# A change to a kernel

A Trainium2 kernel in raw Bass. Each change is traced through the code before it is run; then its result is given, and at the end why.

## The inputs

From the reference program:

~~~python
kernel_name = 'mk_seq_preln_d1_jaxref_r8_8495e8'
~~~

The reference program's inputs, by name, type and shape:

~~~text
L0_attn_x: float32 [4, 1024, 256]
L0_attn_z: float32 [4, 256, 256]
L0_attn_W_bc: float32 [128, 256]
L0_attn_W_dt: float32 [256, 64]
L0_attn_b_dt: float32 [256]
L0_attn_A_log: float32 [256, 32]
L0_attn_D_param: float32 [256]
L0_ffn_conv_w: float32 [256, 2]
L0_ffn_Wq: float32 [256, 128]
L0_ffn_Wk: float32 [256, 128]
L0_ffn_Wv: float32 [256, 256]
L0_ffn_Wg: float32 [256, 256]
L0_ffn_router_w: float32 [16, 16, 2]
L0_ffn_Wout: float32 [256, 256]
~~~

## The kernel

This version passes the check below. Parts that the changes do not touch are left out, as marked.

~~~python
import math
from contextlib import ExitStack
import concourse.bass as bass
from concourse import mybir
F32 = mybir.dt.float32
BF16 = mybir.dt.bfloat16
ALU = mybir.AluOpType
ACT = mybir.ActivationFunctionType
AX = mybir.AxisListType
B, L, D, N, R = 4, 1024, 256, 32, 64
P = 128
EPS = 1e-5
LT = L // P
EARLY = 2
CT = 4
TC = 32
TS = 16
CHUNKS = L // TC
SUBS = TC // TS
# ... lines 20 to 23 left out
GROUPS = 4
GD = D // GROUPS
DQ, DG = 4, D // 4
UNIT_DG = 4
UNITS = DG // UNIT_DG
STEPS = SUBS * GROUPS
UNITS_PER_STEP = UNITS // STEPS
TERMS = 6
# ... lines 32 to 38 stand in the diff
DU_SIDE = TC // 4 * DU_ROW
BANK = 512
H, HK, HV = 16, 8, 16
DK = H * HK
TURNS = 4
COL_V, COL_K = 0, D
COL_DIFF = COL_K + TURNS * DK
COL_Q = COL_DIFF + H
COL_G = COL_Q + DK
WCOLS = COL_G + D
ROPE_BASE = 10000.0
def sub(t, p0, n, off, *dims, pstep=1):
    a = t[p0:p0 + 1]
    return bass.AP(a.tensor, a.offset + off, [[a.ap[0][0] * pstep, n], *[list(d) for d in dims]])
def dram(t, off, *dims):
    return bass.AP(t.tensor, off, [list(d) for d in dims])
def build(nc, x, W_bc, W_dt, b_dt, A_log, D_param, conv_w, Wq, Wk, Wv, Wg, router_w, Wout, out):
    ctx = ExitStack()
    with ctx:
        def sb(name, shape, dt=F32):
            return ctx.enter_context(nc.sbuf_tensor(name, shape, dt))
        def sem(name):
# ... lines 61 to 67 stand in the diff
        base_d = scratch("base", [B, L, D], F32)
        y_d = scratch("y", [4, CHUNKS * 32, TP, D], F32)
# ... lines 70 to 76 left out
        STATE_AT = (3 * HALF_CHUNK, 4 * HALF_CHUNK)
        def decay_at(k, s):
            return DECAY_AT[1][k] if s else DECAY_AT[0]
        delta_mov = [sb(f"delta_mov{k}", [P, DQ * TC * DG], BF16) for k in range(2)]
# ... lines 81 to 92 left out
        w_bcT = sb("w_bcT", [P, 4 * N])
        d_bc = sb("d_bc", [P, D])
        small = sb("small", [P, 1074])
        psum = ctx.enter_context(nc.psum_tensor("psum", [P, 8 * BANK], F32))
        def bank(i, n=1):
            return psum[:, i * BANK:(i + n) * BANK]
        names = """own_made pads_zeroed a_sta_zeroed c_sta_zeroed wv_sum wv_mean
# ... lines 100 to 106 stand in the diff
            rd_ready wvT_psum wvT_ready wvd_psum wvd_ready tables_ready f_turned f_turn
            f_x1 f_stats f_aggr f_veps f_rstd f_shift
# ... lines 109 to 111 left out
        S = {n: sem(n) for n in names}
        FIRST = {n: i + 1 for i, n in enumerate("delta du dhi dres dmid dlo uhi_short uhi ures umid_short umid ulo".split())}
        x_loaded = [sem(f"x_loaded{k}") for k in range(2)]
        base_stored = [sem(f"base_stored{k}") for k in range(2)]
        md_loaded = [sem(f"md_loaded{k}") for k in range(2)]
# ... lines 117 to 119 left out
        NEW = 1
        x_t = [slot(8), slot(20)]
        xn = [slot(16), slot(23)]
        xnT = [slot(19), slot(22)]
# ... lines 124 to 129 left out
        dparts = [[half_slot(18, 0), half_slot(18, 1), half_slot(11, 1)],
                  [half_slot(25, 0), half_slot(25, 1), half_slot(22, 1)]]
        uparts = [[slot(19), slot(17), slot(16)], [slot(24), slot(25), slot(21)]]
# ... lines 133 to 136 left out
        bparts = [t[:, 2 * P:8 * P].bitcast(BF16) for t in b_set]
# ... lines 138 to 151 left out
        a_parts = slot(14)[0:DG, 128:320].bitcast(BF16)
# ... lines 153 to 335 left out
        def routing_columns(pe):
# ... lines 337 to 346 left out
            for h in range(2):
                for a in range(2):
                    mm = nc.tensor.matmul(bank(5)[:, h * H:(h + 1) * H], wvT[:, (a * 2 + h) * P:(a * 2 + h + 1) * P],
# ... lines 350 to 353 left out
        def phase_f_pe(pe):
# ... lines 355 to 365 left out
            def project(lt, b, at, col, n):
                for h in range(2):
                    xc = fxcT[lt % 2][:, (h * B + b) * P:(h * B + b + 1) * P]
                    mm = nc.tensor.matmul(psum[:, at:at + n], xc, w_all[:, h * WCOLS + col:h * WCOLS + col + n],
                                          start=(h == 0), stop=(h == 1))
                return mm
            def queries(lt):
# ... lines 373 to 379 left out
                for b in range(B):
                    mm = project(lt, b, 4 * BANK + (B - 1 - b) * DK, COL_Q, DK)
# ... lines 382 to 394 left out
            def gates_01(lt):
                pe.wait_ge(S["f_qk_prod"], B * lt + 2)
                pe.wait_ge(S["f_df"], 2 * lt + 1)
                for b in (0, 1):
                    mm = project(lt, b, 4 * BANK + (1 - b) * D, COL_G, D)
# ... lines 400 to 456 left out
        def phase_f_act(act):
# ... lines 458 to 518 left out
            for i in range(-1, LT + 2):
                main, ahead, done = 0 <= i < LT, i + 1 < LT, 0 <= i - 2
# ... lines 521 to 539 left out
        def phase_f_dve(dve):
# ... lines 541 to 598 left out
            def count(lt, m):
                n, o = (B - m) * H, PAIR_OFF[m]
                dve.wait_ge(S["f_eq"], 3 * lt + min(m + 1, 3))
                if m > 1:
                    dve.wait_ge(S["f_cnt"], 3 * lt + m - 1)
                V.tensor_tensor(fcnt[:, 0:n], feq[:, 0:n] if m == 1 else fcnt[:, 0:n], feq[:, o:o + n], ALU.add)\
                    .then_inc(S["f_cnt"], 1)
# ... lines 606 to 687 left out
            for i in range(-2, LT + 1):
                main, last = 0 <= i < LT, 0 <= i - 1
# ... lines 690 to 765 left out
        def tiles(eng, body):
            body(0, True, True, True, False)
            with eng.Fori(1, LT - EARLY) as it:
                body(it, False, True, True, False)
# ... lines 770 to 785 stand in the diff
        def settle(eng):
            eng.wait_ge(S["weights_loaded"], 16 * 5)
        def b_blocks(k, s):
# ... lines 789 to 797 stand in the diff
                sp_.dma_start(x_t[k].rearrange("p (b d) -> p b d", b=B),
                              dram(x, p * (P * D), (D, P), (L * D, B), (1, D))).then_inc(x_loaded[k], 16)
# ... lines 800 to 803 left out
            sp_.dma_start(a_log_n.rearrange("p (q n) -> p q n", q=DQ),
                          dram(A_log, 0, (N, DG), (DG * N, DQ), (1, N))).then_inc(S["weights_loaded"], 16)
            sp_.dma_start(d_bc[:, :], dram(D_param, 0, (0, P), (1, D))).then_inc(S["weights_loaded"], 16)
            sp_.dma_start(bdt, dram(b_dt, 0, (1, P), (P, 2)), allow_slow_non_contiguous=True)\
                .then_inc(S["weights_loaded"], 16)
            load_x(1, 1)
# ... lines 810 to 816 stand in the diff
            for b in range(B):
                sp_.dma_start(sub(a_sta, b, DQ * TERMS, b * N, (P, DG), (1, N), pstep=B),
                              dram(a_terms_d, 0, (DG * N, DQ * TERMS), (N, DG), (1, N)))\
                   .then_inc(S["a_sta_loaded"], 16)
            def store_base(p, k):
                settle(sp_)
                sp_.wait_ge(S["base_ready"], p + 1)
                sp_.dma_start(dram(base_d, p * (P * D), (D, P), (L * D, B), (1, D)),
                              x_t[k].rearrange("p (b d) -> p b d", b=B)).then_inc(base_stored[k], 16)
            def store_b(p, k, done):
                settle(sp_)
                sp_.wait_ge(S["blo_ready"], p + 1)
                for s in range(TERMS):
# ... lines 830 to 855 stand in the diff
                    sp_.dma_start(sub(du_mov[k], j * QROWS, QROWS, j // 2 * DU_SIDE, (DU_ROW, TC // 4), (1, DU_ROW)),
                                  dram(du_terms_d, j * DU_ROW + shift_by + c * (TC * DU_ROW),
                                       (L * DU_ROW, QROWS), (4 * DU_ROW, TC // 4), (1, DU_ROW)))\
                        .then_inc(mu_loaded[k], 16)
            def load_b(c, k):
                for j in range(4):
# ... lines 862 to 883 stand in the diff
                settle(sp_)
                sp_.wait_ge(S["y_evac"], c + 1)
                sp_.dma_start(dram(y_d, c * (32 * YROW), (CHUNKS * 32 * YROW, 4), (YROW, 32), (1, YROW)),
                              y_rows[:, :]).then_inc(S["y_stored"], 16)
            def m_tile(lt, first, early, late, last):
                p = lt + 1
                for kk in range(CT):
                    c, k = CT * lt + kk, kk % 2
                    if early and kk == 0:
                        settle(sp_)
# ... lines 894 to 904 stand in the diff
                    if last and kk == 2:
                        settle(sp_)
                        sp_.wait_ge(S["args_ready"], (c + 1) * UNITS)
                        load_f_weights(sp_)
                    if last and kk == 3:
                        settle(sp_)
                        sp_.wait_ge(S["b_ready"], c * STEPS)
                        settle(sp_)
                        sp_.wait_ge(S["y_stored"], 16 * 2 * CT)
                        f_load(sp_, 0, 0)
# ... lines 915 to 939 stand in the diff
            phase_f_sync(sp_)
        @block.gpsimd
        def _(pool):
# ... lines 943 to 949 left out
            pool.affine_select(out=own_batch[:, :], in_=own_batch[:, :], compare_op=ALU.is_ge, fill=0.0,
                               base=0, pattern=[[-N, B]], channel_multiplier=1).then_inc(S["own_made"], 1)
            pool.wait_ge(S["own_made"], 2)
            pool.affine_select(out=own_batch[:, :], in_=own_batch[:, :], compare_op=ALU.is_ge, fill=0.0,
                               base=N - 1, pattern=[[N, B]], channel_multiplier=-1).then_inc(S["own_made"], 1)
# ... lines 955 to 972 left out
            def b_low(p, k):
                pool.wait_ge(S["bmid_ready"], p + 1)
                pool.tensor_tensor(b_blocks(k, 2), by_batch(bf[k]), b_blocks(k, 1), ALU.subtract)\
                    .then_inc(S["blo_ready"], 1)
# ... lines 977 to 981 left out
            pool.memset(du_mov[0][:, :].bitcast(F32), 0.0).then_inc(S["du0_zeroed"], 1)
# ... lines 983 to 988 left out
            pool.wait_ge(S["first_parts"], FIRST["ulo"])
# ... lines 990 to 995 left out
            def early_piece(p, n, first):
# ... lines 997 to 1005 left out
                    base_product(p, NEW, xn[NEW])
# ... lines 1007 to 1013 stand in the diff
                    pool.tensor_tensor(delta[NEW], delta[NEW], sp[NEW], ALU.add).then_inc(S["delta_ready"], 1)
# ... lines 1015 to 1022 stand in the diff
                    pool.tensor_tensor(delta[NEW], delta[NEW], dparts[NEW][0], ALU.subtract).then_inc(S["dres_ready"], 1)
                if n == 13:
# ... lines 1025 to 1030 stand in the diff
                if n == 18:
                    pool.wait_ge(S["u_short"], 2 * p)
                    pool.tensor_tensor(du[NEW], du[NEW], u_short[NEW], ALU.subtract).then_inc(S["ulo_ready"], 1)
            def contraction_columns(c, k, kk, first, lt):
                if not (first and kk < 2):
                    pool.wait_ge(S["contract_done"], 2 * c - 2)
                if kk == 0:
                    pool.wait_ge(S["c_ready"], lt + 1)
# ... lines 1039 to 1045 left out
            def m_tile(lt, first, early, late, last):
                for kk in range(CT):
                    c, k = CT * lt + kk, kk % 2
                    start = first and kk == 0
                    for s in range(SUBS):
                        for g in range(GROUPS):
                            G = c * STEPS + s * GROUPS + g
                            unfed = start and s == 0
                            if s == 0:
                                pool.wait_ge(S["exp_done"], c * UNITS + (g + 1) * (UNITS // GROUPS))
# ... lines 1056 to 1058 left out
                            at = decay_at(k, s) + g * GD * TS
                            seg = arena[:, at:at + GD * TS].rearrange("p (d t) -> p d t", t=TS)
                            at = STATE_AT[1 - s] + g * GD * TS
# ... lines 1062 to 1089 left out
        def _(pe):
# ... lines 1091 to 1096 left out
            for h in range(2):
                nc.tensor.transpose(bank(6)[0:R, 256 + h * P:256 + (h + 1) * P],
                                    w_dt_n[:, h * R:(h + 1) * R], ident[:, :])
                last = nc.tensor.transpose(bank(6)[:, h * P:(h + 1) * P], w_bc_n[:, h * P:(h + 1) * P], ident[:, :])
            last.then_inc(S["wT_psum"], 1)
            pe.wait_ge(S["wT_ready"], 1)
            for h in range(2):
                mm = nc.tensor.matmul(bank(7)[:, h * D:(h + 1) * D], w_bc_n[0:R, h * P:(h + 1) * P],
                                      w_dtT, start=True, stop=True)
            mm.then_inc(S["weff_psum"], 1)
            spare(4, 3)
            def xn_transposes(k, h, at):
                for b in range(B):
                    tr = nc.tensor.transpose(bank(at)[:, b * P:(b + 1) * P], xn[k][:, b * D + h * P:b * D + (h + 1) * P],
                                             ident[:, :])
                tr.then_inc(S["xnT_psum"], 1)
# ... lines 1113 to 1125 stand in the diff
                for b in range(2):
                    for h in range(2):
                        o = h * BANK + (2 * r + b) * P
                        tr = nc.tensor.transpose(bank(at)[:, b * D + h * P:b * D + (h + 1) * P], duT[k][:, o:o + P],
                                                 ident[:, :])
                tr.then_inc(S["duT_psum"], 1)
            def first_z(k, half, at):
                z_mul(k, half, at, 0)
                z_mul(k, half, at, 1).then_inc(S["z_psum"], 1)
# ... lines 1135 to 1137 left out
            pe.wait_ge(S["weff_ready"], 1)
            pe.wait_ge(S["xnT_ready"], 2)
# ... lines 1140 to 1146 stand in the diff
            pe.wait_ge(S["ct_ready"], 1)
            c_transpose(0, 1, 0)
            spare(4, 6)
            pe.wait_ge(S["first_parts"], FIRST["du"])
            pe.wait_ge(S["z_taken"], 2)
# ... lines 1152 to 1156 left out
            pe.wait_ge(S["bhi_ready"], 1)
            pe.wait_ge(S["z_taken"], 4)
# ... lines 1159 to 1165 stand in the diff
                if started:
                    pe.wait_ge(S["exp_done"], c * UNITS + u - 1)
                for i in range(UNIT_DG):
                    dg = u * UNIT_DG + i
                    mm = nc.tensor.matmul(
# ... lines 1171 to 1173 left out
                mm.then_inc(S["args_ready"], 1)
                return mm
            def contract(k, s, sets):
                for r in sets:
                    for j in range(4):
                        pi = SETS * s + r
                        mm = nc.tensor.matmul(
                            psum[32 * j:32 * j + 32, 6 * BANK:6 * BANK + TP * D],
                            c_sta[k][:, (pi * 4 + j) * 32:(pi * 4 + j + 1) * 32],
# ... lines 1183 to 1196 stand in the diff
                        pe.wait_ge(S["bhi_ready"], p + 1)
                        pe.wait_ge(S["du_ready"], p)
                    else:
                        pe.wait_ge(S["duT_taken"], 2 * p + 1)
                    du_transposes(NEW, r, 7)
            def early_piece(p, n):
                if n == 20:
                    pe.wait_ge(S["duT_taken"], 2 * p)
# ... lines 1205 to 1209 left out
                if n in (24, 26, 28, 30):
# ... lines 1211 to 1213 left out
                    if half == 1 and h == 0:
                        pe.wait_ge(S["z_taken"], 2 * p + 1)
                    mm = z_mul(NEW, half, 7, h)
                    if h == 1:
                        mm.then_inc(S["z_psum"], 1)
            pe.wait_ge(md_loaded[0], 16 * MD_LOADS)
            for u in range(FIRST_UNITS):
                mm = decay_args(0, 0, u, u >= 2)
            pe.wait_ge(S["duT_taken"], 2)
            pe.wait_ge(S["bhi_ready"], 1)
            pe.wait_ge(S["c_ready"], 1)
            def m_tile(lt, first, early, late, last):
                for kk in range(CT):
# ... lines 1227 to 1229 left out
                    for s in range(SUBS):
                        for g in range(GROUPS):
                            step = s * GROUPS + g
# ... lines 1233 to 1236 left out
                            for half in range(2):
                                for tg in (1, 2, 3, 0):
                                    d0 = g * GD + half * (GD // 2)
                                    o = (pair_bank + half) * BANK + 4 * tg
                                    mm = nc.tensor.matmul(
# ... lines 1242 to 1246 left out
                            for half in range(2):
                                mm = nc.tensor.matmul(
# ... lines 1249 to 1251 left out
                            mm.then_inc(S["b_ready"], 1)
                            if not (start and s == 0):
# ... lines 1254 to 1260 left out
                                if g % 2 == 1:
                                    mm = contract(pk, ps, [g // 2])
                                if g == 3:
# ... lines 1264 to 1273 stand in the diff
                                if ahead and u == 0:
                                    pe.wait_ge(md_loaded[1 - k], 16 * MD_LOADS * (2 * lt + (kk + 1) // 2 + 1))
                                mm = decay_args(c + ahead, (k + ahead) % 2, u, True)
# ... lines 1277 to 1280 left out
            pe.wait_ge(S["scan_done"], CHUNKS * STEPS)
# ... lines 1282 to 1284 left out
        def _(act):
# ... lines 1286 to 1289 left out
            nc.scalar.copy(w_bcT[:, :].rearrange("p (h n) -> p h n", h=2),
                           sub(psum, 0, P, 6 * BANK + R, (P, 2), (1, 2 * N))).then_inc(S["wT_ready"], 1)
# ... lines 1292 to 1316 left out
            def take_cb(p, k, at):
                act.wait_ge(S["bc_psum"], p + 1)
                nc.scalar.copy(ct[k], bank(at)[:, P:2 * P]).then_inc(S["ct_ready"], 1)
                nc.scalar.copy(bf[k], bank(at)[:, 0:P])
                nc.scalar.copy(b_blocks(k, 0), by_batch(bank(at)[:, 0:P])).then_inc(S["bhi_ready"], 1)
            def take_c(p, at, o):
                act.wait_ge(S["cT_psum"], p + 1)
                nc.scalar.copy(c_cur[:, :], bank(at)[:, o:o + P]).then_inc(S["c_ready"], 1)
            def b_middle(p, k):
                act.wait_ge(S["bres_ready"], p + 1)
                nc.scalar.copy(b_blocks(k, 1), by_batch(bf[k])).then_inc(S["bmid_ready"], 1)
            def take_du(p, k, r, at):
                act.wait_ge(S["duT_psum"], 2 * p + r + 1)
                nc.scalar.copy(du[k][:, r * BANK:(r + 1) * BANK].rearrange("p (b d q) -> p b d q", b=2, q=DQ),
                               sub(psum, 0, P, at * BANK, (D, 2), (1, DG), (DG, DQ))).then_inc(S["duT_taken"], 1)
# ... lines 1332 to 1344 left out
                take_du(0, 0, r, 2 + r)
            b_middle(0, 0)
# ... lines 1347 to 1364 stand in the diff
                    sub(arena, 0, P, u * 16 * TS, (TS, 16), (decay_at(k, 1), SUBS), (1, TS)),
                    sub(psum, 0, P, (4 + u % 2) * BANK, (TC, 16), (TS, SUBS), (1, TS)), ACT.Exp)\
                    .then_inc(S["exp_done"], 1)
# ... lines 1368 to 1391 stand in the diff
                if n == 9:
# ... lines 1393 to 1398 stand in the diff
                    nc.scalar.copy(u_short[NEW], du[NEW]).then_inc(S["u_short"], 1)
                if n == 12:
                    act.wait_ge(S["u_short"], 2 * p - 1)
                    act.wait_ge(S["dlo_ready"], p)
                    nc.scalar.copy(uparts[NEW][0], u_short[NEW]).then_inc(S["uhi_ready"], 1)
                if n == 14:
                    act.wait_ge(S["ures_ready"], p)
                    act.wait_ge(S["uhi_ready"], p)
                    nc.scalar.copy(u_short[NEW], du[NEW]).then_inc(S["u_short"], 1)
# ... lines 1408 to 1414 stand in the diff
                    normalise(p, 0)
                if n == 15:
                    normalise(p, 1)
                if n == 20:
                    act.wait_ge(S["umid_ready"], p - 1)
                    act.wait_ge(S["ulo_ready"], p - 1)
                    take_xnT(p, NEW, 0, 7)
                if n == 22:
                    act.wait_ge(S["d_stored"], 16 * D_STORES * (p - 1))
# ... lines 1424 to 1430 stand in the diff
            for u in range(FIRST_UNITS):
                exps(0, 0, u)
            def first_homes_free(u):
                if u == 0:
                    act.wait_ge(base_stored[0], 16)
                if u == 8:
# ... lines 1437 to 1443 stand in the diff
                    start = first and kk == 0
                    for step in range(STEPS):
                        if step == 4 and not start:
                            act.wait_ge(S["contract_done"], 2 * c)
                            if not first or kk > 1:
                                act.wait_ge(S["y_stored"], 16 * (c - 1))
                            y_copy()
                        for ahead, u in units_at(first, kk, step):
                            if ahead and last and kk == 3:
                                continue
                            if ahead and u % (UNITS // GROUPS) == 0:
                                act.wait_ge(S["scan_done"], c * STEPS + u // (UNITS // GROUPS) + 1)
# ... lines 1456 to 1467 stand in the diff
            act.wait_ge(S["y_stored"], 16 * (CHUNKS - 1))
            y_copy()
            phase_f_act(act)
        @block.vector
        def _(dve):
            def zero(t):
                nc.vector.memset(t[:, :].bitcast(F32), 0.0).then_inc(S["zeros_ready"], 1)
# ... lines 1475 to 1510 left out
                nc.vector.tensor_copy(parts[0], t).then_inc(S["first_parts"], 1)
                dve.wait_ge(S["first_parts"], FIRST[high])
                nc.vector.tensor_tensor(t, t, parts[0], ALU.subtract).then_inc(S["first_parts"], 1)
                dve.wait_ge(S["first_parts"], FIRST[rest])
                nc.vector.tensor_copy(parts[1], t).then_inc(S["first_parts"], 1)
                dve.wait_ge(S["first_parts"], FIRST[middle])
                nc.vector.tensor_tensor(parts[2], t, parts[1], ALU.subtract).then_inc(S["first_parts"], 1)
            def made(high):
# ... lines 1519 to 1527 left out
            hi, mid, lo = dparts[0]
            dve.wait_ge(S["sp_ln"], 1)
            nc.vector.tensor_tensor(delta[0], delta[0], sp[0], ALU.add).then_inc(S["first_parts"], 1)
            made("delta")
            nc.vector.tensor_tensor(duT[0], delta[0], xnT[0], ALU.mult).then_inc(S["first_parts"], 1)
            nc.vector.tensor_copy(hi, delta[0]).then_inc(S["first_parts"], 1)
            made("dhi")
            nc.vector.tensor_tensor(delta[0], delta[0], hi, ALU.subtract).then_inc(S["first_parts"], 1)
            made("dres")
            nc.vector.tensor_copy(mid, delta[0]).then_inc(S["first_parts"], 1)
            made("dmid")
            dve.wait_ge(S["duT_psum"], 2)
            nc.vector.tensor_tensor(lo, delta[0], mid, ALU.subtract).then_inc(S["first_parts"], 1)
            hi, mid, lo = uparts[0]
            dve.wait_ge(S["duT_taken"], 2)
            dve.wait_ge(S["bc_psum"], 1)
            nc.vector.tensor_copy(u_short[0], du[0]).then_inc(S["first_parts"], 1)
            made("uhi_short")
            nc.vector.tensor_copy(hi, u_short[0]).then_inc(S["first_parts"], 1)
            nc.vector.tensor_tensor(du[0], du[0], u_short[0], ALU.subtract).then_inc(S["first_parts"], 1)
            made("ures")
            nc.vector.tensor_copy(u_short[0], du[0]).then_inc(S["first_parts"], 1)
            made("umid_short")
            nc.vector.tensor_copy(mid, u_short[0]).then_inc(S["first_parts"], 1)
            nc.vector.tensor_tensor(lo, du[0], u_short[0], ALU.subtract).then_inc(S["first_parts"], 1)
# ... lines 1553 to 1566 left out
            dve.wait_ge(S["a_stored"], 16 * TERMS)
            dve.wait_ge(S["weff_ready"], 1)
            dve.wait_ge(S["base_ready"], 2)
            def m_tile(lt, first, early, late, last):
                for kk in range(CT):
                    c, k = CT * lt + kk, kk % 2
                    for s in range(SUBS):
                        for g in range(GROUPS):
                            step = s * GROUPS + g
                            G = c * STEPS + step
                            dve.wait_ge(S["decay_reset"], G + 1)
                            dve.wait_ge(S["b_ready"], G + 1)
# ... lines 1579 to 1585 stand in the diff
                            nc.vector.tensor_tensor_scan(
                                arena[:, STATE_AT[s] + o:STATE_AT[s] + o + GD * TS],
                                arena[:, decay_at(k, s) + o:decay_at(k, s) + o + GD * TS],
                                psum[:, 2 * (step % 2) * BANK:(2 * (step % 2) + 2) * BANK], 0.0,
# ... lines 1590 to 1610 left out
~~~

## The check

Each version is built for the chip and then run in the instruction-level simulator with its race detector on. The run must end, and the outputs must be finite and agree with the reference within bounds. A version can fail by a data race, a semaphore race, a deadlock, NaN or inf, wrong values, a read of memory that it has not written, or a refusal by the build. The simulator fills memory that was never written with NaN and refuses most reads of bytes that still belong to an earlier tile.

## Change 1, to the kernel above

~~~diff
--- before.py
+++ after.py
@@ -32,7 +32,8 @@
 PARTS = 3
 MOVING_PART = (0, 1, 2, 0, 1, 0)
 STATION_PART = (0, 0, 0, 1, 1, 2)
-RUNS = ((0, 3), (3, 2), (5, 1))
+D_ENTRIES = (0, 1, 0, 2)
+A_STATION = (0, 0, 1, 1, 2, 0)
 ROWS = DQ * TERMS * B
 QROWS = TERMS * B
 DU_ROW = 2 * D
@@ -61,7 +62,7 @@
             return ctx.enter_context(nc.semaphore(name))
         def scratch(name, shape, dt):
             return nc.dram_tensor(name, shape, dt).ap()
-        delta_terms_d = scratch("delta_terms", [LT, PARTS, B, CT, D, TC], BF16)
+        delta_terms_d = scratch("delta_terms", [LT, len(D_ENTRIES), B, CT, D, TC], BF16)
         du_terms_d = scratch("du_terms", [TERMS, B, L, DU_ROW], BF16)
         b_terms_d = scratch("b_terms", [TERMS, B, L, P], BF16)
         a_terms_d = scratch("a_terms", [DQ, TERMS, DG, N], BF16)
@@ -100,7 +101,7 @@
             wv_centred weights_loaded ident_zeroed ident_ready zeros_ready du0_zeroed du1_zeroed wT_psum wT_ready weff_psum weff_ready
             a_exp a_split a_stored a_sta_loaded stats_done var_done veps_ready rstd_ready shift_ready
             first_xn xn_ready xnT_psum xnT_ready z_psum z_abs z_taken bc_psum ct_ready cT_psum c_ready sp_exp sp_ln
-            first_parts d0_stored b0_stored u0_stored b_stored d_stored u_stored
+            first_parts d0_first b0_first u0_first d0_stored b0_stored u0_stored b_stored d_stored uhi_stored u_stored
             delta_ready du_ready dhi_ready dres_ready dmid_ready dlo_ready duT_psum duT_taken u_short uhi_ready ures_ready umid_ready
             ulo_ready bhi_ready bres_ready bmid_ready blo_ready xd_ready base_ready half_ready args_ready exp_done
             b_ready carry_ready decay_reset scan_done contract_done cpad_ready y_evac y_stored fw_loaded
@@ -770,16 +771,12 @@
             body(LT - EARLY, False, False, True, False)
             body(LT - 1, False, False, False, True)
         AHEAD = 2
-        FIRST_UNITS = UNITS // GROUPS
+        FIRST_UNITS = 3 * UNITS // GROUPS
         def units_at(first, kk, step):
-            if first and kk == 0 and step < GROUPS - 1:
-                return [(0, (step + 1) * FIRST_UNITS + i) for i in range(FIRST_UNITS)]
-            if first and kk == 0 and step == GROUPS - 1:
-                return [(1, i) for i in range(2 * UNITS_PER_STEP)]
-            if kk == 0 and step < AHEAD:
-                return []
-            if kk == CT - 1 and step >= AHEAD:
-                edges = (0, 3, 6, 9, 12, 14, UNITS)
+            if first and kk == 0 and step < AHEAD:
+                return [(0, u) for u in range(FIRST_UNITS, UNITS)] if step == 0 else []
+            if kk == 0 and step >= AHEAD:
+                edges = (0, 2, 2, 4, 6, 9, 12)
                 return [(1, u) for u in range(edges[step - AHEAD], edges[step - AHEAD + 1])]
             at = (step - AHEAD) % STEPS * UNITS_PER_STEP
             return [(int(step >= AHEAD), at + i) for i in range(UNITS_PER_STEP)]
@@ -789,9 +786,12 @@
             return sub(bparts[k], 0, P, s * B * P, (P + N, B), (1, N))
         def by_batch(t):
             return t.rearrange("p (b n) -> p b n", b=B)
-        MD_LOADS = DQ * len(RUNS)
+        MD_LOADS = DQ
         MU_LOADS = 8
-        D_STORES = 2 * PARTS
+        D_STORES = 2 * len(D_ENTRIES)
+        D_LATER = D_STORES * (CT - 1)
+        HI_TERMS = MOVING_PART.count(0)
+        MIDLO_TERMS = TERMS - HI_TERMS
         @block.sync
         def _(sp_):
             def load_x(p, k):
@@ -810,7 +810,7 @@
             sp_.wait_ge(S["a_split"], 5)
             for s in range(TERMS):
                 sp_.dma_start(dram(a_terms_d, s * DG * N, (N, DG), (TERMS * DG * N, DQ), (1, N)),
-                              a_parts.rearrange("p (s q n) -> p s q n", s=3, q=DQ)[:, STATION_PART[s]])\
+                              a_parts.rearrange("p (s q n) -> p s q n", s=3, q=DQ)[:, A_STATION[s]])\
                    .then_inc(S["a_stored"], 16)
             sp_.wait_ge(S["a_stored"], 16 * TERMS)
             sp_.wait_ge(S["a_sta_zeroed"], 1)
@@ -830,26 +830,32 @@
                     part = bparts[k][:, STATION_PART[s] * B * P:(STATION_PART[s] + 1) * B * P]
                     sp_.dma_start(dram(b_terms_d, s * (B * L * P) + p * (P * P), (P, P), (L * P, B), (1, P)),
                                   part.rearrange("p (b n) -> p b n", b=B)).then_inc(S[done], 16)
-            def store_delta(p, k, s, done):
+            def store_delta(p, e):
                 for h in range(2):
-                    sp_.dma_start(dram(delta_terms_d, (p * PARTS + s) * (B * CT * D * TC) + h * P * TC,
+                    sp_.dma_start(dram(delta_terms_d, (p * len(D_ENTRIES) + e) * (B * CT * D * TC) + h * P * TC,
                                        (TC, P), (D * TC, B * CT), (1, TC)),
-                                  dparts[k][s][:, h * BANK:(h + 1) * BANK].rearrange("p (c t) -> p c t", t=TC))\
-                        .then_inc(S[done], 16)
-            def store_du(p, part):
+                                  dparts[NEW][D_ENTRIES[e]][:, h * BANK:(h + 1) * BANK]
+                                  .rearrange("p (c t) -> p c t", t=TC)).then_inc(S["d_stored"], 16)
+            def store_first_delta(e, cc, done):
+                for h in range(2):
+                    sp_.dma_start(dram(delta_terms_d, e * (B * CT * D * TC) + cc * (D * TC) + h * P * TC,
+                                       (TC, P), (CT * D * TC, B), (1, TC)),
+                                  dparts[0][D_ENTRIES[e]][:, h * BANK:(h + 1) * BANK]
+                                  .rearrange("p (b c t) -> p b c t", b=B, t=TC)[:, :, cc, :]).then_inc(S[done], 16)
+            def store_du(p, part, done):
                 for s in range(TERMS):
                     if MOVING_PART[s] == part:
                         sp_.dma_start(dram(du_terms_d, s * (B * L * DU_ROW) + p * (P * DU_ROW),
                                            (DU_ROW, P), (L * DU_ROW, B), (1, DU_ROW)),
                                       uparts[NEW][part].bitcast(BF16).rearrange("p (b n) -> p b n", b=B))\
-                            .then_inc(S["u_stored"], 16)
+                            .then_inc(S[done], 16)
             def load_md(lt, cc):
                 k = cc % 2
                 for q in range(DQ):
-                    for row, parts in RUNS:
-                        sp_.dma_start(sub(delta_mov[k], q * QROWS + row * B, parts * B, q * TC * DG, (1, TC * DG)),
-                                      dram(delta_terms_d, lt * (PARTS * B * CT * D * TC) + (cc * D + q * DG) * TC,
-                                           (CT * D * TC, parts * B), (1, TC * DG))).then_inc(md_loaded[k], 16)
+                    sp_.dma_start(sub(delta_mov[k], q * QROWS, QROWS, q * TC * DG, (1, TC * DG)),
+                                  dram(delta_terms_d, lt * (len(D_ENTRIES) * B * CT * D * TC) + (cc * D + q * DG) * TC,
+                                       (B * CT * D * TC, 2), (CT * D * TC, 3 * B), (1, TC * DG)))\
+                        .then_inc(md_loaded[k], 16)
             def load_du(c, k):
                 for j in range(4):
                     shift_by = 1 - j % 2
@@ -862,22 +868,44 @@
                     sp_.dma_start(sub(b_sta[k], j * QROWS, QROWS, 0, (P, TC // 4), (1, P)),
                                   dram(b_terms_d, j * P + c * (TC * P), (L * P, QROWS), (4 * P, TC // 4),
                                        (1, P))).then_inc(mu_loaded[k], 16)
+            sp_.wait_ge(S["first_parts"], FIRST["dhi"])
+            store_first_delta(0, 0, "d0_first")
+            store_first_delta(2, 0, "d0_first")
+            sp_.wait_ge(S["first_parts"], FIRST["dmid"])
+            store_first_delta(1, 0, "d0_first")
+            sp_.wait_ge(S["first_parts"], FIRST["dlo"])
+            store_first_delta(3, 0, "d0_first")
+            for e in range(len(D_ENTRIES)):
+                store_first_delta(e, 1, "d0_stored")
+            sp_.wait_ge(S["zeros_ready"], 1)
+            sp_.wait_ge(S["d0_first"], 16 * D_STORES)
+            load_md(0, 0)
+            for cc in range(2, CT):
+                for e in range(len(D_ENTRIES)):
+                    store_first_delta(e, cc, "d0_stored")
+            sp_.wait_ge(S["du0_zeroed"], 1)
+            sp_.wait_ge(S["u0_first"], 16 * TERMS)
+            load_du(0, 0)
+            sp_.wait_ge(S["b0_first"], 16 * TERMS)
+            load_b(0, 0)
+            for s in range(TERMS):
+                if MOVING_PART[s]:
+                    sp_.dma_start(dram(du_terms_d, s * (B * L * DU_ROW) + TC * DU_ROW,
+                                       (DU_ROW, P - TC), (L * DU_ROW, B), (1, DU_ROW)),
+                                  uparts[0][MOVING_PART[s]].bitcast(BF16)[TC:P, :].rearrange("p (b n) -> p b n", b=B))\
+                       .then_inc(S["u0_stored"], 16)
+            for s in range(TERMS):
+                part = bparts[0][TC:P, STATION_PART[s] * B * P:(STATION_PART[s] + 1) * B * P]
+                sp_.dma_start(dram(b_terms_d, s * (B * L * P) + TC * P, (P, P - TC), (L * P, B), (1, P)),
+                              part.rearrange("p (b n) -> p b n", b=B)).then_inc(S["b0_stored"], 16)
             store_base(0, 0)
-            for s, made in enumerate(("dhi", "dmid", "dlo")):
-                sp_.wait_ge(S["first_parts"], FIRST[made])
-                store_delta(0, 0, s, "d0_stored")
-            sp_.wait_ge(S["zeros_ready"], 1)
-            sp_.wait_ge(S["d0_stored"], 16 * D_STORES)
-            load_md(0, 0)
-            sp_.wait_ge(S["du0_zeroed"], 1)
-            sp_.wait_ge(S["u0_stored"], 16 * TERMS)
-            load_du(0, 0)
-            sp_.wait_ge(S["b0_stored"], 16 * TERMS)
-            load_b(0, 0)
             sp_.wait_ge(S["zeros_ready"], 2)
+            sp_.wait_ge(S["d0_stored"], 16 * D_LATER)
             load_md(0, 1)
             sp_.wait_ge(S["du1_zeroed"], 1)
+            sp_.wait_ge(S["u0_stored"], 16 * TERMS)
             load_du(1, 1)
+            sp_.wait_ge(S["b0_stored"], 16 * TERMS)
             load_b(1, 1)
             store_base(1, 1)
             def store_y(c):
@@ -894,11 +922,11 @@
                         sp_.wait_ge(base_stored[1], 16 * p)
                         load_x(lt + 2, 1)
                     if late and kk == 2:
-                        for part, ready in ((0, "uhi_ready"), (2, "ulo_ready"), (1, "umid_ready")):
-                            settle(sp_)
-                            sp_.wait_ge(S[ready], p)
-                            store_du(p, part)
-                    if not (last and kk >= 2):
+                        store_b(p, NEW, "b_stored")
+                        settle(sp_)
+                        sp_.wait_ge(S["d_stored"], 16 * D_STORES * p)
+                        load_md(p, 0)
+                    elif not (last and kk >= 2):
                         settle(sp_)
                         sp_.wait_ge(S["args_ready"], (c + 1) * UNITS)
                         load_md(lt + (kk + 2) // CT, (kk + 2) % CT)
@@ -915,25 +943,38 @@
                         f_load(sp_, 1, 1)
                     if late and kk == 1:
                         settle(sp_)
+                        sp_.wait_ge(S["dhi_ready"], p)
+                        store_delta(p, 0)
+                        store_delta(p, 2)
+                        settle(sp_)
                         sp_.wait_ge(S["dmid_ready"], p)
-                        store_delta(p, NEW, 0, "d_stored")
-                        store_delta(p, NEW, 1, "d_stored")
+                        store_delta(p, 1)
+                    if not (first and kk == 0):
+                        store_y(c - 1)
+                    if late and kk == 1:
                         settle(sp_)
                         sp_.wait_ge(S["dlo_ready"], p)
-                        store_delta(p, NEW, 2, "d_stored")
-                    if not (first and kk == 0):
-                        store_y(c - 1)
-                    if late and kk == 0:
-                        store_b(p, NEW, "b_stored")
+                        store_delta(p, 3)
+                    if late and kk == 2:
+                        for part, ready, done in ((0, "uhi_ready", "uhi_stored"), (2, "ulo_ready", "u_stored"),
+                                                  (1, "umid_ready", "u_stored")):
+                            settle(sp_)
+                            sp_.wait_ge(S[ready], p)
+                            store_du(p, part, done)
                     if early and kk == 3:
                         store_base(lt + 2, 1)
                     if not (last and kk >= 2):
                         settle(sp_)
                         sp_.wait_ge(S["b_ready"], (c + 1) * STEPS)
+                        if kk == 2:
+                            settle(sp_)
+                            sp_.wait_ge(S["b_stored"], 16 * TERMS * p)
                         load_b(c + 2, k)
                         if kk == 2:
                             settle(sp_)
-                            sp_.wait_ge(S["u_stored"], 16 * TERMS * p)
+                            sp_.wait_ge(S["uhi_stored"], 16 * HI_TERMS * p)
+                            settle(sp_)
+                            sp_.wait_ge(S["u_stored"], 16 * MIDLO_TERMS * p)
                         load_du(c + 2, k)
             tiles(sp_, m_tile)
             store_y(CHUNKS - 1)
@@ -1007,7 +1048,7 @@
                 if n == 27:
                     base_sum(p, NEW, xn[NEW])
             def late_piece(p, n):
-                if n == 4:
+                if n == 9:
                     b_rest(p, NEW)
                 if n == 7:
                     pool.wait_ge(S["sp_ln"], p + 1)
@@ -1015,8 +1056,6 @@
                 if n == 8:
                     pool.wait_ge(S["delta_ready"], p)
                     pool.tensor_tensor(duT[NEW], delta[NEW], xnT[NEW], ALU.mult).then_inc(S["du_ready"], 1)
-                if n == 9:
-                    b_low(p, NEW)
                 if n == 10:
                     pool.wait_ge(S["du_ready"], p)
                     pool.wait_ge(S["dhi_ready"], p)
@@ -1025,6 +1064,8 @@
                     pool.wait_ge(S["dmid_ready"], p)
                     pool.tensor_tensor(dparts[NEW][2], delta[NEW], dparts[NEW][1], ALU.subtract)\
                         .then_inc(S["dlo_ready"], 1)
+                if n == 14:
+                    b_low(p, NEW)
                 if n == 15:
                     pool.wait_ge(S["u_short"], 2 * p - 1)
                     pool.tensor_tensor(du[NEW], du[NEW], u_short[NEW], ALU.subtract).then_inc(S["ures_ready"], 1)
@@ -1113,13 +1154,12 @@
             def z_mul(k, half, at, h):
                 return nc.tensor.matmul(bank(at), w_eff[:, h * D + half * P:h * D + (half + 1) * P],
                                         xnT[k][:, h * BANK:(h + 1) * BANK], start=(h == 0), stop=(h == 1))
-            def cb_products(k, at):
-                for b in range(B):
-                    for h in range(2):
-                        mm = nc.tensor.matmul(sub(psum, 0, P, at * BANK + b * N, (P, 2), (1, N)),
-                                              xnT[k][:, h * BANK + b * P:h * BANK + (b + 1) * P],
-                                              w_bcT[:, h * 2 * N:(h + 1) * 2 * N], start=(h == 0), stop=(h == 1))
-                mm.then_inc(S["bc_psum"], 1)
+            def cb_batch(k, at, b):
+                for h in range(2):
+                    mm = nc.tensor.matmul(sub(psum, 0, P, at * BANK + b * N, (P, 2), (1, N)),
+                                          xnT[k][:, h * BANK + b * P:h * BANK + (b + 1) * P],
+                                          w_bcT[:, h * 2 * N:(h + 1) * 2 * N], start=(h == 0), stop=(h == 1))
+                return mm
             def c_transpose(k, at, o):
                 nc.tensor.transpose(bank(at)[:, o:o + P], ct[k], ident[:, :]).then_inc(S["cT_psum"], 1)
             def du_transposes(k, r, at):
@@ -1140,7 +1180,9 @@
             for half in range(2):
                 first_z(0, half, 2 + half)
             pe.wait_ge(S["wT_ready"], 2)
-            cb_products(0, 0)
+            for b in range(B):
+                mm = cb_batch(0, 0, b)
+            mm.then_inc(S["bc_psum"], 1)
             pe.wait_ge(S["first_xn"], 2)
             for h in range(2):
                 xn_transposes(1, h, 4 + h)
@@ -1159,7 +1201,7 @@
             for made in ("uhi", "ures", "umid", "ulo"):
                 pe.wait_ge(S["first_parts"], FIRST[made])
                 spare(6, 0)
-            pe.wait_ge(S["d0_stored"], 16 * D_STORES)
+            pe.wait_ge(S["d0_first"], 16 * D_STORES)
             spare(16, 0)
             pe.wait_ge(S["a_sta_loaded"], 16 * B)
             def decay_args(c, k, u, started):
@@ -1183,14 +1225,22 @@
                             sub(arena, 0, P, STATE_AT[s] + TP * (4 * r + j), (TS, D), (1, TP)),
                             start=(pi == 0), stop=(pi == SETS * SUBS - 1), skip_group_check=True)
                 return mm
-            def own_piece(p, n):
-                if n == 0:
+            def next_piece(p, n, early):
+                if n == CT * STEPS - 1:
                     pe.wait_ge(S["ct_ready"], p + 1)
+                    if early:
+                        pe.wait_ge(S["z_taken"], 2 * p + 4)
+                    else:
+                        pe.wait_ge(S["duT_taken"], 2 * p + 2)
                     c_transpose(NEW, 7, 2 * P)
             def late_piece(p, n):
-                if n == 0:
-                    pe.wait_ge(S["z_taken"], 2 * p + 2)
-                    cb_products(NEW, 7)
+                if n in (0, 2, 4, 6):
+                    if n == 0:
+                        pe.wait_ge(S["z_taken"], 2 * p + 2)
+                        pe.wait_ge(S["c_ready"], p)
+                    mm = cb_batch(NEW, 7, n // 2)
+                    if n == 6:
+                        mm.then_inc(S["bc_psum"], 1)
                 if n in (8, 10):
                     r = (n - 8) // 2
                     if r == 0:
@@ -1264,10 +1314,10 @@
                                     mm.then_inc(S["contract_done"], 1)
                             if late:
                                 late_piece(lt + 1, kk * STEPS + step)
-                            if not first:
-                                own_piece(lt, kk * STEPS + step)
                             if early:
                                 early_piece(lt + 2, kk * STEPS + step)
+                            if late:
+                                next_piece(lt + 1, kk * STEPS + step, early)
                             for ahead, u in units_at(first, kk, step):
                                 if ahead and last and kk == 3:
                                     continue
@@ -1347,18 +1397,25 @@
             act.wait_ge(S["xd_ready"], 2)
             take_z(1, 1, 0, 6)
             take_z(1, 1, 1, 7)
-            for part, ready in enumerate(("uhi", "umid", "ulo")):
-                act.wait_ge(S["first_parts"], FIRST[ready])
+            def store_first_du(part, lo, hi, done):
                 for s in range(TERMS):
                     if MOVING_PART[s] == part:
-                        act.dma_start(dram(du_terms_d, s * (B * L * DU_ROW), (DU_ROW, P), (L * DU_ROW, B), (1, DU_ROW)),
-                                      uparts[0][part].bitcast(BF16).rearrange("p (b n) -> p b n", b=B))\
-                            .then_inc(S["u0_stored"], 16)
+                        act.dma_start(dram(du_terms_d, s * (B * L * DU_ROW) + lo * DU_ROW,
+                                           (DU_ROW, hi - lo), (L * DU_ROW, B), (1, DU_ROW)),
+                                      uparts[0][part].bitcast(BF16)[lo:hi, :].rearrange("p (b n) -> p b n", b=B))\
+                            .then_inc(S[done], 16)
+            act.wait_ge(S["first_parts"], FIRST["uhi"])
+            store_first_du(0, 0, TC, "u0_first")
             act.wait_ge(S["blo_ready"], 1)
             for s in range(TERMS):
-                part = bparts[0][:, STATION_PART[s] * B * P:(STATION_PART[s] + 1) * B * P]
-                act.dma_start(dram(b_terms_d, s * (B * L * P), (P, P), (L * P, B), (1, P)),
-                              part.rearrange("p (b n) -> p b n", b=B)).then_inc(S["b0_stored"], 16)
+                part = bparts[0][0:TC, STATION_PART[s] * B * P:(STATION_PART[s] + 1) * B * P]
+                act.dma_start(dram(b_terms_d, s * (B * L * P), (P, TC), (L * P, B), (1, P)),
+                              part.rearrange("p (b n) -> p b n", b=B)).then_inc(S["b0_first"], 16)
+            act.wait_ge(S["first_parts"], FIRST["umid"])
+            store_first_du(1, 0, TC, "u0_first")
+            act.wait_ge(S["first_parts"], FIRST["ulo"])
+            store_first_du(2, 0, TC, "u0_first")
+            store_first_du(0, TC, P, "u0_stored")
             def exps(c, k, u):
                 act.wait_ge(S["args_ready"], c * UNITS + u + 1)
                 nc.scalar.activation(
@@ -1368,24 +1425,23 @@
             def y_copy():
                 nc.scalar.copy(y_rows[:, :].rearrange("p (u q d) -> p u q d", u=TP, q=DQ),
                                sub(psum, 0, P, 6 * BANK, (1, TP), (TP, DQ), (TP * DQ, DG))).then_inc(S["y_evac"], 1)
-            def own_piece(p, n):
-                if n == 1:
+            def next_piece(p, n):
+                if n == CT * STEPS - 1:
                     act.wait_ge(S["cpad_ready"], TP * CT * p)
                     take_c(p, 7, 2 * P)
             def late_piece(p, n, first):
                 if n == 0:
                     exp_part(p, NEW)
+                if n == 2:
                     ln_part(p, NEW)
-                if n == 1:
+                if n == 6:
                     if not first:
                         act.wait_ge(S["b_stored"], 16 * TERMS * (p - 1))
                     take_cb(p, NEW, 7)
-                if n == 5:
-                    b_middle(p, NEW)
                 if n == 7:
                     act.wait_ge(S["delta_ready"], p)
                     if not first:
-                        act.wait_ge(S["u_stored"], 16 * TERMS * (p - 1))
+                        act.wait_ge(S["u_stored"], 16 * MIDLO_TERMS * (p - 1))
                     nc.scalar.copy(dparts[NEW][0], delta[NEW]).then_inc(S["dhi_ready"], 1)
                 if n == 8:
                     take_du(p, NEW, 0, 7)
@@ -1393,6 +1449,7 @@
                     act.wait_ge(S["dres_ready"], p)
                     nc.scalar.copy(dparts[NEW][1], delta[NEW]).then_inc(S["dmid_ready"], 1)
                 if n == 10:
+                    b_middle(p, NEW)
                     take_du(p, NEW, 1, 7)
                 if n == 11:
                     act.wait_ge(S["duT_taken"], 2 * p + 2)
@@ -1408,7 +1465,6 @@
                 if n == 19:
                     act.wait_ge(S["u_short"], 2 * p)
                     act.wait_ge(S["d_stored"], 16 * D_STORES * p)
-                    act.wait_ge(S["b_stored"], 16 * TERMS * p)
                     nc.scalar.copy(uparts[NEW][1], u_short[NEW]).then_inc(S["umid_ready"], 1)
             def early_piece(p, n):
                 if n == 14:
@@ -1424,7 +1480,7 @@
                     take_xnT(p, NEW, 1, 7)
                 if n == 26:
                     act.wait_ge(S["base_ready"], p + 1)
-                    act.wait_ge(S["u_stored"], 16 * TERMS * (p - 1))
+                    act.wait_ge(S["uhi_stored"], 16 * HI_TERMS * (p - 1))
                     take_z(p, NEW, 0, 7)
                 if n == 30:
                     take_z(p, NEW, 1, 7)
@@ -1437,7 +1493,7 @@
                     act.wait_ge(S["b0_stored"], 16 * TERMS)
                 if u == 12:
                     act.wait_ge(S["first_parts"], FIRST["ulo"])
-                    act.wait_ge(S["d0_stored"], 16 * D_STORES)
+                    act.wait_ge(S["d0_stored"], 16 * D_LATER)
             def m_tile(lt, first, early, late, last):
                 for kk in range(CT):
                     c, k = CT * lt + kk, kk % 2
@@ -1456,12 +1512,12 @@
                             if first and kk + ahead == 1:
                                 first_homes_free(u)
                             exps(c + ahead, (k + ahead) % 2, u)
-                        if not first:
-                            own_piece(lt, kk * STEPS + step)
                         if late:
                             late_piece(lt + 1, kk * STEPS + step, first)
                         if early:
                             early_piece(lt + 2, kk * STEPS + step)
+                        if late:
+                            next_piece(lt + 1, kk * STEPS + step)
             tiles(act, m_tile)
             copy_routing_columns(act)
             act.wait_ge(S["contract_done"], 2 * CHUNKS)
@@ -1579,7 +1635,7 @@
                             if first and kk == 0 and step == 4:
                                 dve.wait_ge(S["u0_stored"], 16 * TERMS)
                             if first and kk == 0 and step == 6:
-                                dve.wait_ge(S["d0_stored"], 16 * D_STORES)
+                                dve.wait_ge(S["d0_stored"], 16 * D_LATER)
                             if g == 0 and not (first and kk == 0):
                                 dve.wait_ge(S["contract_done"], 2 * c + s - 1)
                             o = g * GD * TS
~~~

### Trace

1. Hunks, in diff order.
 - `RUNS` is replaced by `D_ENTRIES` and `A_STATION`. `delta_terms_d` grows from 3 to 4 entries.
 - Semaphores `d0_first`, `b0_first`, `u0_first` and `uhi_stored` are added.
 - `FIRST_UNITS` goes from 4 to 12 and `units_at` is rewritten (PE and ACT order, banks 4 and 5).
 - `MD_LOADS` becomes 4 and `D_STORES` 8. `D_LATER`, `HI_TERMS` and `MIDLO_TERMS` are new.
 - `a_terms_d` is stored with `A_STATION`. `store_delta`, `store_first_delta`, `store_du` and `load_md` change.
 - The sync prologue is reordered, with `store_base(0, 0)` later.
 - Sync `m_tile`: `store_b` moves to kk 2, a separate branch there issues `load_md(p, 0)`, and the delta and du stores move.
 - Pool: `b_rest` goes to n 9 and `b_low` to n 14.
 - PE: `cb_batch` splits the bank 7 products over n 0, 2, 4, 6. The C transpose moves to n 31.
 - ACT: first stores split by rows; pieces at n 2, 6, 10, 31; wait counts change.
 - DVE: the step 6 wait uses `D_LATER`.

2. Do the six products keep their pairs? The source of `load_md` is `(B * CT * D * TC, 2), (CT * D * TC, 3 * B)`: entries 0, 1, 2, then 1, 2, 3. Through `D_ENTRIES` those are parts 0, 1, 0, 1, 0, 2. With `A_STATION` 0, 0, 1, 1, 2, 0 the pairs are (0,0), (1,0), (0,1), (1,1), (0,2), (2,0). The old tuples give the same set. The destination has 24 partitions and the source 2 x 12 rows of the same length. The y store likewise pairs (4, 32) with 128 partitions. Closed.

3. Do the prologue counts add up?
 - `d0_first`: 4 entries x 2 halves = 8 = `D_STORES`. `d0_stored`: 3 chunks x 8 = 24 = `D_LATER`.
 - `u0_first`: 3 + 2 + 1 = 6. `u0_stored`: 3 from ACT plus 3 from sync = 6. `b0_first` and `b0_stored`: 6 each.
 - Later rows of the mid and low u parts go out after sync has met all of `u0_first`, which ACT issues only after `umid` and `ulo`.
 - `load_md(0, 1)` waits for `16 * D_LATER`, `load_du(1, 1)` for `u0_stored`, and `load_b(1, 1)` for `b0_stored`.
 Each load follows its writer.

4. Does the new unit schedule lose or repeat a unit? UNITS = 64 / 4 = 16.
 - The prologue makes 0..11 of chunk 0, and step 0 makes 12..15.
 - At kk 0, steps 2..7 with edges 0, 2, 2, 4, 6, 9, 12 make 0..11 of the next chunk.
 - At kk 1, steps 0 and 1 have `at` = 12 and 14, so units 12..15 of the current chunk; steps 2..7 make 0..11 ahead.
 - The last chunk receives 12..15 at steps 0 and 1.
 Every unit occurs once and in order. For later use: units 12..15 of any chunk after the first are made inside that chunk.

5. Can the base or delta homes be overwritten early? `first_homes_free` still waits for `base_stored[0]`, `b0_stored` and `d0_stored` before chunk 1 exps. First-part delta reads precede `md_loaded[0]`, hence `args_ready`, hence every exp. Moving `store_base(0, 0)` later only delays ACT; sync reaches it without waiting for chunk 1. No cycle appears there.

6. Is `delta_mov[0]` free when the next tile's first chunk is loaded? Trip lt = 0, p = 1, kk = 2, c = 2, k = 0. The removed path was:
 `sp_.wait_ge(S["args_ready"], (c + 1) * UNITS)`
 with value 48, then `load_md(1, 0)`. The new path is:
 `store_b(p, NEW, "b_stored")`
 `sp_.wait_ge(S["d_stored"], 16 * D_STORES * p)`
 `load_md(p, 0)`
 joined to the old by `elif not (last and kk >= 2)`. So the wait for 48 does not run in a late tile. `load_md(p, 0)` writes `delta_mov[0]`, with k = cc % 2 = 0. Chunk 2 also has k = 0, and its arguments are read by `decay_args(2, 0, u, True)`. By step 4, units 0..11 run at kk 1 and units 12..15 run at kk 2, steps 0 and 1.

7. Does some other wait order those four units before the load?
 - `d_stored` 128 depends on `dhi_ready`, `dmid_ready` and `dlo_ready` of tile 1. Pool's printed chain issues `dlo_ready` at n 13, which is kk 1 step 5.
 - `store_b` waits for `blo_ready` 2. Pool gives it at n 14, kk 1 step 6, after `bmid_ready`, which ACT gives at n 10. None of these needs a chunk 2 argument of unit 12 or above.
 - The preceding sync instructions belong to kk 1: `args_ready` 32, `y_stored` traffic, and `b_ready` at (1 + 1) * 8 = 16. PE increments `b_ready` for step 7 of chunk 1 before it issues that step's units, and before kk 2 begins. It therefore covers neither units 10 and 11 nor 12..15.
 - `settle` waits for `weights_loaded`, met long before.

8. Could omitted lines supply the order? Pool's step body (lines 1062 to 1089) is left out, but at kk 1 its printed wait is `exp_done` of chunk 1. A dependency of that step on chunk 2 unit 15 would have to reach past PE's own later steps, and nothing printed suggests it. Sync's printed kk 2 path has no such wait.

9. Would the engines order it physically? The Trainium skill's SBUF page says DMA and engine ports are separate, and its overview says engines synchronise only through semaphores. The matmuls read `delta_mov[0]` as SBUF operand while the DMA replaces it, so this is a write after read with no edge. It recurs in the middle tiles with p = lt + 1. The last tile takes neither branch at kk 2.

10. Remaining places.
 - `load_md` at kk 0, 1 and 3 keeps its `args_ready` wait.
 - `load_b` at kk 2 waits for `b_stored`, and `load_du` for `uhi_stored` 48 * p and `u_stored` 48 * p, matching the 3 + 3 stores.
 - On bank 7, `late_piece` at n 0 waits `z_taken` 2p + 2 and `c_ready` p, so the moved transpose has been taken. At n 31 PE waits `z_taken` 2p + 4, which ACT gives at n 30. No hang.
 - `dparts[NEW][0]` is rewritten after `d_stored` of the previous tile, waited in the early piece.

11. Weighing: deadlock, values and space show no support. The missing `args_ready` wait before `load_md(p, 0)` is an unordered DMA write against PE reads in the first tile, on every schedule as far as edges go. The forecast is a data race on `delta_mov[0]`, which the detector should report before values are compared.

Verdict before the run: it fails with a data race (chance of passing: 10 in 100).

### Result

The version failed with a data race.

~~~text
RaceCondition: Single-core race (core 0)
WRITE(delta_mov0) without proper synchronization with prior op READ(delta_mov0) which is PE instruction #480, but this WRITE is only synchronized with PE instructions through #475. The current op is SDMA packets on HWDGE queue of SP (qSPDynamicHW) engines 0,1 (#124 on engine 0).
Prior Instruction I-2858 :  PE Matmult wait:S[exp_done]>=41 out=[dt.float32@psum_set+2048:[[4096, 128], [1, 128]]] in=[dt.bfloat16@delta_mov0_set+1280:[[8192, 96], [2048, 4], [1, 32]], dt.bfloat16@a_sta_set+5120:[[8192, 96], [1, 128]]] start_tensor_calc=True stop_tensor_calc=True tile_size=(128, 128) tile_position=(0, 0) 
Current Instruction I-218 :  SP DMACopy wait:S[d_stored]>=128 out=[dt.bfloat16@delta_mov0_set:[[8192, 24], [1, 1], [1, 2048]]] in=[dt.bfloat16@delta_terms_set+524288:[[131072, 2], [32768, 12], [1, 2048]]] queue=qSPDynamicHW mode=Copy oob_is_err=True cce_op=AluOpType.bypass single_packet=False ant_dge_precooked=False  update:S[md_loaded0]+=16
~~~

## Trying a fix

Step 6 names the fault. `exp_done` >= 41 is 32 + 10 - 1, and offset 1280 is `dg` 40, so PE was reading chunk 2's unit 10. The SP load of `delta_mov0` waited only for `d_stored` >= 128. It must also wait for `args_ready` 48.

~~~diff
--- before.py
+++ after.py
@@ -925,4 +925,6 @@
                         store_b(p, NEW, "b_stored")
                         settle(sp_)
+                        sp_.wait_ge(S["args_ready"], (c + 1) * UNITS)
+                        settle(sp_)
                         sp_.wait_ge(S["d_stored"], 16 * D_STORES * p)
                         load_md(p, 0)
~~~

At `args_ready` (c + 1) * UNITS every matmul that reads chunk c's `delta_mov[0]` has finished, in the first and middle tiles alike. PE issues units 12..15 at kk 2, steps 0 and 1, and nothing printed there needs this load, so a deadlock is unlikely. Chunk 3's increments follow the counted ones on PE. The remaining risk is a hidden race from the other relaxed waits, such as `uhi_stored` at n 26, whose slots are partly left out. Chance of passing: 87 in 100.

The patched version passed the check.

The pass confirms that the missing `args_ready` wait was the fault and that no other race or deadlock appears in this check; the patched version was not run on a chip. The patch cures the fault. It gives up the overlap of this load with chunk 2's last argument matmuls, which was never safe. It keeps the rest of the change; the other printed `load_md` calls in `m_tile` already have the wait.

## Why change 1 failed

A DMA refill of a buffer that an engine such as PE reads must be ordered after the last reader of the old bytes as well as after the new data. Before change 1, the wait on `args_ready` for `(c + 1) * UNITS` stood directly before this load in every tile that issued it, and the increment sits on each unit's last matmul. A chip is exposed too: the Trainium skill's overview says engines synchronise only through semaphores and calls unsynchronised access a real hazard. Its effect there is not run.

The trace in hindsight. Steps 6, 7 and 9 decide the case, and they hold. Step 7's remark that `b_ready` 16 "covers neither units 10 and 11 nor 12..15" fits the message. Step 8 rested on left-out Pool lines ("nothing printed suggests it"); the failing run settles that doubt, since it found no order between those matmuls and the load. The patched version passed with that one wait added, so the relaxed waits that step 10 reviewed raised no further failure in this check.

To carry over. When a buffer refill moves into a new branch and the old path becomes its `elif`, list the waits left behind. Check that some remaining wait covers the last reader of that buffer, not just the source data's readiness.
